# A change to a kernel

A Trainium2 kernel in raw Bass. Each change is traced through the code before it is run; then its result is given, and at the end why.

## The inputs

From the reference program:

~~~python
kernel_name = 'mk_xattn_seq_d2_seqx_r4_ddf4c1'
~~~

The reference program's inputs, by name, type and shape:

~~~text
x: float32 [4, 512, 256]
ctx_768: float32 [4, 1601, 192]
L0_xattn_Wq1: float32 [256, 1024]
L0_xattn_Wk1: float32 [256, 1024]
L0_xattn_Wv1: float32 [256, 1024]
L0_xattn_Wo1: float32 [1024, 256]
L0_xattn_bo1: float32 [256]
L0_xattn_Wq2: float32 [256, 1024]
L0_xattn_Wk2: float32 [192, 1024]
L0_xattn_Wv2: float32 [192, 1024]
L0_xattn_Wo2: float32 [1024, 256]
L0_xattn_bo2: float32 [256]
L0_xattn_Wp: float32 [256, 2048]
L0_xattn_bp: float32 [2048]
L0_xattn_Wf: float32 [1024, 256]
L0_xattn_bf: float32 [256]
L0_xattn_g1: float32 [256]
L0_xattn_b1: float32 [256]
L0_xattn_g2: float32 [256]
L0_xattn_b2: float32 [256]
L0_xattn_g3: float32 [256]
L0_xattn_b3: float32 [256]
L1_xattn_sq_w: float32 [256, 256]
L1_xattn_sk_w: float32 [256, 256]
L1_xattn_sv_w: float32 [256, 256]
L1_xattn_so_w: float32 [256, 256]
L1_xattn_so_b: float32 [256]
L1_xattn_cq_w: float32 [256, 256]
L1_xattn_ck_w: float32 [192, 256]
L1_xattn_cv_w: float32 [192, 256]
L1_xattn_co_w: float32 [256, 256]
L1_xattn_co_b: float32 [256]
L1_xattn_n1_g: float32 [256]
L1_xattn_n1_b: float32 [256]
L1_xattn_n2_g: float32 [256]
L1_xattn_n2_b: float32 [256]
L1_xattn_n3_g: float32 [256]
L1_xattn_n3_b: float32 [256]
L1_xattn_n4_g: float32 [256]
L1_xattn_n4_b: float32 [256]
L1_xattn_f1_w1: float32 [256, 1024]
L1_xattn_f1_b1: float32 [1024]
L1_xattn_f1_w2: float32 [1024, 256]
L1_xattn_f1_b2: float32 [256]
L1_xattn_f2_w1: float32 [256, 1024]
L1_xattn_f2_b1: float32 [1024]
L1_xattn_f2_w2: float32 [1024, 256]
L1_xattn_f2_b2: float32 [256]
~~~

## The kernel

This version passes the check below. Parts that the changes do not touch are left out, as marked.

~~~python
from contextlib import ExitStack
import concourse.bass as bass
from concourse import mybir
F32 = mybir.dt.float32
F32R = mybir.dt.float32r
ALU = mybir.AluOpType
ACT = mybir.ActivationFunctionType
AX = mybir.AxisListType
P = 128
B = 4
NQ = 512
DIM = 256
KT = DIM // P
# ... lines 14 to 16 left out
SC = 1601
SCP = SC + 1
HEADS = 16
FF = 1024
FT = FF // P
EPS = 1e-5
BANK = 512
class Attention:
    def __init__(self, name, layer, keys, cross):
        self.name, self.layer, self.keys, self.cross = name, layer, keys, cross
# ... lines 27 to 31 left out
        self.NG = B * self.groups_b
        self.kp = keys + keys % 2
        self.NC = -(-keys // P)
        self.NCP = -(-self.NC // 2)
        self.U = self.NCP * self.G
        self.scale = self.dh ** -0.5
        self.NB = -(-keys // BANK)
        self.blk = keys if self.NB == 1 else 402
        self.block_at = [0] if self.NB == 1 else [0, 400, 800, keys - 402]
        self.rows = self.inner // self.groups_b
    def chunk_rows(self, c):
        return min(P, self.keys - c * P)
    def pair(self, cp):
        return [c for c in (2 * cp, 2 * cp + 1) if c < self.NC]
SELF0 = Attention("self0", 0, NQ, False)
CROSS0 = Attention("cross0", 0, SC, True)
SELF1 = Attention("self1", 1, NQ, False)
CROSS1 = Attention("cross1", 1, SC, True)
VECTORS = [("L0_xattn_bo1", 2), ("L0_xattn_bo2", 2), ("L0_xattn_bp", 16), ("L0_xattn_bf", 2),
           ("L0_xattn_g1", 2), ("L0_xattn_b1", 2), ("L0_xattn_g2", 2), ("L0_xattn_b2", 2),
           ("L0_xattn_g3", 2), ("L0_xattn_b3", 2), ("L1_xattn_so_b", 2), ("L1_xattn_co_b", 2),
           ("L1_xattn_n1_g", 2), ("L1_xattn_n1_b", 2), ("L1_xattn_n2_g", 2), ("L1_xattn_n2_b", 2),
           ("L1_xattn_n3_g", 2), ("L1_xattn_n3_b", 2), ("L1_xattn_n4_g", 2), ("L1_xattn_n4_b", 2),
           ("L1_xattn_f1_b1", 8), ("L1_xattn_f1_b2", 2), ("L1_xattn_f2_b1", 8), ("L1_xattn_f2_b2", 2)]
VEC_AT, _n = {}, 0
for _name, _w in VECTORS:
    VEC_AT[_name] = _n
    _n += _w
NVEC = _n
def words(ap):
    return ap.bitcast(F32) if ap.dtype == F32R else ap
class Program:
    def __init__(self, nc, ins, out, keep):
        self.nc, self.ins, self.out, self.keep = nc, ins, out, keep
        self.phase_sems, self.old_sems, self.handles, self.old_handles = ExitStack(), ExitStack(), [], []
        def dram(name, shape, dt):
            return nc.dram_tensor(name, shape, dt, kind="Internal").ap()
        self.x = dram("x_scratch", [B, P, KT, NQ], F32)
        self.q, self.k, self.v, self.o = {}, {}, {}, {}
        for a in (SELF0, CROSS0, SELF1, CROSS1):
            self.q[a.name] = [dram(f"q_{p}_{a.name}", [a.NG, a.rows, NQ], F32) for p in ("hi", "lo")]
# ... lines 73 to 78 stand in the diff
        self.ident = self.sbuf("ident", [P, P], F32)
        self.den_pick = self.sbuf("den_pick", [P, 4], F32)
    def sbuf(self, name, shape, dt):
        return self.keep.enter_context(self.nc.sbuf_tensor(name, shape, dt))
    def sem(self, name):
        handle = self.phase_sems.enter_context(self.nc.semaphore(name))
        self.handles.append(handle)
        return handle
    def start_phase(self):
        self.old_sems.close()
        self.old_sems, self.old_handles = self.phase_sems, self.handles
        self.phase_sems, self.handles = ExitStack(), []
    def clear_old(self, pool):
        for handle in self.old_handles:
            pool.sem_clear(handle)
    def vcol(self, name, t):
        at = VEC_AT[name] + t
        return self.vec[:, at:at + 1]
def setup_phase(pr):
    nc = pr.nc
    pr.start_phase()
    vec_loaded, const_step = pr.sem("vec_loaded"), pr.sem("const_step")
    with ExitStack() as st:
        block = st.enter_context(nc.Block())
        @block.sync
        def _(sp):
            sp.dma_start(pr.vec[:], pr.ins["vec"]).then_inc(vec_loaded, 16)
            sp.wait_ge(vec_loaded, 16)
        @block.gpsimd
        def _(pool):
            nc.gpsimd.memset(pr.ones[:], 1.0)
            nc.gpsimd.memset(pr.mean_ones[:], 1.0 / DIM)
            nc.gpsimd.memset(pr.ident[:], 0.0).then_inc(const_step, 1)
            nc.gpsimd.memset(pr.den_pick[:], 0.0).then_inc(const_step, 1)
            pool.wait_ge(const_step, 2)
            nc.gpsimd.affine_select(out=pr.ident[:], in_=pr.ident[:], compare_op=ALU.not_equal, fill=1.0,
                                    base=0, pattern=[[-1, P]], channel_multiplier=1).then_inc(const_step, 1)
            nc.gpsimd.affine_select(out=pr.den_pick[:], in_=pr.den_pick[:], compare_op=ALU.not_equal, fill=1.0,
                                    base=-16, pattern=[[-32, 4]], channel_multiplier=1).then_inc(const_step, 1)
            pool.wait_ge(const_step, 4)
def project_phase(pr, name, after=None, ff=None, attn=None, x_in=None, x_out=None):
# ... lines 120 to 124 left out
    cross = a is not None and a.cross
    qt = a.inner // P if attn else 0
    kcols = ([(0, NQ)] if not cross else [(0, 402), (402, 400), (802, 400), (1202, 400)]) if attn else []
    vhalf = a.inner // min(a.inner, BANK) if attn else 0
    vw = a.inner // vhalf if attn else 0
    NV = a.NC if attn else 0
    AHEAD = {("mean", 0), ("var", 0), ("scale", 0), ("shift", 0), ("after", 0), ("after", 1), ("residual", 0)}
    prologue = [("after", 0), ("after", 1), ("residual", 0)] * bool(after)
    prologue += [("mean", 0), ("var", 0), ("scale", 0), ("shift", 0)]
    qs = [("q", m) for m in range(qt)]
    ks = [("k", m) for m in range(qt * len(kcols))]
    vs = [("v", ch) for ch in range(NV)]
    kvs = sorted(ks + vs, key=lambda step: (step[1] + 0.5) / len(ks if step[0] == "k" else vs))
    gates = [("gate", m) for m in range(FT)] + [("gate_end", 0)]
    outs = [("out", m) for m in range(KT)]
    if ff and attn and cross:
        order = (gates[:1] + [("context", 0)] + gates[1:] + outs + [("after", 0), ("mean", 1), ("swap_x", 0)]
                 + ks[:2] + [("var", 1), ("after", 1)] + ks[2:4] + [("scale", 1)] + ks[4:6] + [("shift", 1)]
                 + ks[6:] + [("residual", 0)] + qs + [("mean", 0)] + vs[:3] + [("var", 0)] + vs[3:6]
                 + [("scale", 0)] + vs[6:8] + [("shift", 0)] + vs[8:])
    elif ff and attn:
        order = (gates + outs + [("after", 0), ("mean", 1), ("swap_x", 0), ("var", 1), ("after", 1),
                                 ("scale", 1), ("shift", 1), ("residual", 0)] + qs[:1] + [("mean", 0)] + qs[1:]
                 + ks[:1] + [("var", 0)] + ks[1:] + vs[:2] + [("scale", 0), ("shift", 0)] + vs[2:])
    elif attn and cross:
        order = ([("swap_x", 0)] + qs[:4] + [("context", 0)] + qs[4:] + [("after", 0), ("after", 1),
                 ("residual", 0)] + kvs[:2] + [("mean", 0)] + kvs[2:5] + [("var", 0)] + kvs[5:8] + [("scale", 0)]
                 + kvs[8:10] + [("shift", 0)] + kvs[10:])
    elif attn:
        order = ([("swap_x", 0)] + qs[:4] + [("mean", 0)] + qs[4:6] + [("var", 0)] + qs[6:] + kvs[:5]
                 + [("scale", 0)] + kvs[5:] + [("shift", 0)])
    else:
        order = gates + [("after", 0)] + outs + [("swap_x", 0), ("after", 1), ("residual", 0), ("mean", 0),
                                                 ("var", 0), ("scale", 0), ("shift", 0)]
# ... lines 159 to 166 left out
    NAB = 2 if after else 4
    NSPLIT = qt * (1 + len(kcols))
    SPL = 4
    VPL = 4 if cross and ff else 2
# ... lines 171 to 177 left out
    def sem(what):
        return pr.sem(f"{name}_{what}")
    w_raw = [sem(f"w_raw{s}") for s in range(5 + bool(ff) + geglu)]
    w_hi, w_split = sem("w_hi"), sem("w_split")
    x_loaded, o_loaded, x_stored = sem("x_loaded"), sem("o_loaded"), sem("x_stored")
    ctx_loaded, ctx_hi_done, ctx_split = sem("ctx_loaded"), sem("ctx_hi_done"), sem("ctx_split")
    d_tile, d_read, a_tile, a_read = sem("d_tile"), sem("d_read"), sem("a_tile"), sem("a_read")
    r_tile, r_read = sem("r_tile"), sem("r_read")
    HALVES = [slice(0, NQ // 2), slice(NQ // 2, NQ)]
    centred = sem("centred")
    squared, inverted, rooted, scaled = sem("squared"), sem("inverted"), sem("rooted"), sem("scaled")
    z_hi_done, z_done = sem("z_hi_done"), sem("z_done")
    u_hi, u_lo, hi_done = sem("u_hi"), sem("u_lo"), sem("hi_done")
    split_stored = [sem(f"split_stored{s}") for s in range(SPL)]
    pad_done = sem("pad_done")
    v_stored = [sem(f"v_stored{s}") for s in range(VPL)]
    with ExitStack() as st:
        def sb(what, shape, dt=F32):
            return st.enter_context(nc.sbuf_tensor(f"{name}_{what}", shape, dt))
# ... lines 197 to 230 left out
        ps = st.enter_context(nc.psum_tensor(f"{name}_ps", [P, 8, BANK], F32))
        pieces, split_by = [], {}
        for which, hi, lo, p, t, n in weights:
            src = pr.ins[which].rearrange("(t p) n -> p t n", p=p)
            for_context = cross and which in attn[4:6]
            step = 1 if for_context else max(1, 1024 // n)
# ... lines 237 to 254 left out
        block = st.enter_context(nc.Block())
        def product3(out, w, wsl, y, ysl, kts):
            n = 0
            for kt in range(kts):
                for wi, yi in ((0, 0), (0, 1), (1, 0)):
                    last = nc.tensor.matmul(out, w[wi][(slice(None), kt) + wsl], y[yi][(slice(None), kt) + ysl],
# ... lines 261 to 263 left out
        def product5(out, x_, xsl, y, ysl):
# ... lines 265 to 268 left out
            for n, (p_, r_) in enumerate(pairs):
                last = nc.tensor.matmul(out, p_[:, xsl], r_[:, ysl], start=(n == 0), stop=(n == 4))
# ... lines 271 to 277 left out
        def _(sp):
            def load_x(b):
                sp.dma_start(x_from[:], x_in[bass.ds(b, 1)].rearrange("b p t n -> (b p) t n")).then_inc(x_loaded, 16)
# ... lines 281 to 290 left out
            def store_split(b, step, d, scr, m, c0, w):
                n = split_no[step]
                sp.wait_ge(d_read, 1 + d_count(b, d) + 1)
# ... lines 294 to 296 left out
            def element(b, steps, more):
                d = ac = 0
                if after and more:
                    sp.wait_ge(r_read, KT * (b + 1))
                    load_x(b + 1)
                for kind, m in steps:
                    if kind == "swap_x":
                        if x_out is not None:
                            sp.wait_ge(d_read, 1 + d_count(b, d))
                            sp.dma_start(x_out[bass.ds(b, 1)].rearrange("b p t n -> (b p) t n"), x[:])\
                                .then_inc(x_stored, 16)
                        elif more:
                            sp.wait_ge(d_read, 1 + d_count(b, d))
                            load_x(b + 1)
                    elif (kind, m) == ("after", 1) and more > 1:
                        sp.wait_ge(r_tile, KT * (b + 2))
                        load_o(b + 2)
                    elif kind == "context":
                        if more:
                            sp.wait_ge(ctx_split, b + 1)
# ... lines 317 to 321 left out
                    elif kind == "v":
                        sp.wait_ge(a_read, 1 + b * NA + ac + vhalf)
                        r = a.chunk_rows(m)
                        dst = pr.v[a.name][bass.ds(b * a.groups_b, a.groups_b), 0:r, m, :]
# ... lines 326 to 357 left out
        def _(pool):
            pr.clear_old(pool)
            if attn and a.layer == 1:
                pad = v_sb[:].rearrange("p s (h m) -> p (s h) m", m=32)
                nc.gpsimd.memset(pad[:, :, 16:32], 0.0).then_inc(pad_done, 1)
                pool.wait_ge(pad_done, 1)
                nc.gpsimd.memset(pad[:, :, 16:17], 1.0).then_inc(pad_done, 1)
        @block.tensor
        def _(pe):
            def element(b, steps):
# ... lines 368 to 376 left out
                def statistic(src):
                    out = d_bank()
                    for kt in range(KT):
                        last = nc.tensor.matmul(out, pr.mean_ones[:], src[:, kt, :],
                                                start=(kt == 0), stop=(kt == KT - 1))
                    last.then_inc(d_tile, 1)
                for kind, m in steps:
# ... lines 384 to 403 left out
                    elif kind == "gate":
# ... lines 405 to 407 left out
                        g0 = FF * geglu + m * P
# ... lines 409 to 417 left out
                    elif kind in ("q", "k", "v"):
                        pe.wait_ge(w_split, len(pieces))
                        if kind == "q" or not cross:
                            pe.wait_ge(z_done, ln_no(last_ln(), b) + 1)
                            src = z[-1]
# ... lines 423 to 427 left out
                        elif kind == "k":
                            t, c0, w = k_place(m)
                            rows, cols, out = slice(t * P, (t + 1) * P), slice(c0, c0 + w), d_bank()[:, 0:w]
                            if cross:
                                last = product5(out, wk, rows, c, cols)
                            else:
                                last = product3(out, wk, (rows,), src, (cols,), KT)
                            last.then_inc(d_tile, 1)
                        else:
                            r = a.chunk_rows(m)
                            for hf in range(vhalf):
                                rows, cols = slice(m * P, m * P + r), slice(hf * vw, (hf + 1) * vw)
                                out = a_bank()[0:r, 0:vw]
                                if cross:
                                    last = product5(out, c, rows, wv, cols)
# ... lines 443 to 627 left out
def attend_phase(pr, name, a):
    nc = pr.nc
    pr.start_phase()
    G, M, NC, NCP, U, NG, KP, NB, S = a.G, a.M, a.NC, a.NCP, a.U, a.NG, a.kp, a.NB, a.keys
    wide = a.layer == 0
    SLOTS = 3 if a.cross else 4
    RC = SLOTS
    IH = 4 * NB
    NI = IH * G
# ... lines 637 to 639 left out
    E = NC * G
    MXB, SCB = (3, 3) if a.cross else (4, 2)
# ... lines 642 to 654 left out
    if wide and NCP > 2:
        RECIP_AT = [DEN_AT + 2 + k for k in range(4)]
        DIVIDE_AT = RECIP_AT[3] + 1
    elif wide:
        RECIP_AT, DIVIDE_AT = [DEN_AT + 2, DEN_AT + 4, DEN_AT + 4, DEN_AT + 5], DEN_AT + 5
    else:
        DIVIDE_AT = DEN_AT + 2
    HIGH_AT = DIVIDE_AT + 1
# ... lines 663 to 670 left out
    def sem(what):
        return pr.sem(f"{name}_{what}")
    loaded = [sem(f"loaded{r}") for r in range(SLOTS)]
    loaded2 = [sem(f"loaded_second{r}") for r in range(SLOTS)]
    zeros_set, first_zeros, ones_set = sem("zeros_set"), sem("first_zeros"), sem("ones_set")
    item_done, item_read, max_done = sem("item_done"), sem("item_read"), sem("max_done")
    row_done, row_copied = sem("row_done"), sem("row_copied")
    st_done, exp_done, pv_done, pv_copied = sem("st_done"), sem("exp_done"), sem("pv_done"), sem("pv_copied")
    pool_sum, dve_sum, merged = sem("pool_sum"), sem("dve_sum"), sem("merged")
    den_done, den_copied, inverted, divided = sem("den_done"), sem("den_copied"), sem("inverted"), sem("divided")
    spread = sem("spread")
    aux_read = den_copied if wide else divided
    o_hi_done, o_lo_done = sem("o_hi_done"), sem("o_lo_done")
    o_stored = [sem(f"o_stored{s}") for s in range(SLOTS)]
    with ExitStack() as st:
        def sb(what, shape, dt=F32):
            return st.enter_context(nc.sbuf_tensor(f"{name}_{what}", shape, dt))
        MR = 64 if wide else 96
        ROWS = 65 if wide else P
        kst = [sb(f"k_stack{r}", [P, G, KP], F32R) for r in range(SLOTS)]
        qst = [sb(f"q_stack{r}", [P, G, NQ], F32R) for r in range(SLOTS)]
# ... lines 692 to 694 left out
        prob = sb("prob", [P, RC, G, 2, BANK])
        blk_max = sb("blk_max", [P, SLOTS, G, 4, NB])
        row_max = sb("row_max", [P, SLOTS, G, 4, 1]) if NB > 1 else blk_max
# ... lines 698 to 700 left out
        if wide:
            den = sb("den", [P, SLOTS, NQ])
        else:
            inv_cols = sb("inv_cols", [P, SLOTS, 4 * G])
        o_full = sb("o_full", [P, SLOTS, NQ])
        o_hi, o_lo = sb("o_hi", [P, SLOTS, NQ], F32R), sb("o_lo", [P, SLOTS, NQ], F32R)
        mx = st.enter_context(nc.psum_tensor(f"{name}_mx", [P, MXB, BANK], F32))
        sc = st.enter_context(nc.psum_tensor(f"{name}_sc", [P, SCB, BANK], F32))
        pv = st.enter_context(nc.psum_tensor(f"{name}_pv", [P, BANK], F32))
        aux = st.enter_context(nc.psum_tensor(f"{name}_aux", [P, BANK], F32))
        block = st.enter_context(nc.Block())
# ... lines 712 to 732 left out
        def _(sp):
            def load(q, c):
                r, one = c % SLOTS, bass.ds(SLOTS * q + c, 1)
                k_hi, k_lo = (t[one].rearrange("g (h r) s -> r (g h) s", h=G) for t in pr.k[a.name])
                q_hi, q_lo = (t[one].rearrange("g (h r) s -> r (g h) s", h=G) for t in pr.q[a.name])
                if wide:
                    moves = [(kst[r][0:64], k_hi), (kst[r][64:128], k_lo), (qst[r][0:64], q_hi),
                             (qst[r][64:128], q_hi), (k2[r][0:64], k_hi), (q2[r][0:64], q_lo)]
                else:
                    moves = [(kst[r][16 * n:16 * n + 16], (k_hi, k_lo)[n % 2]) for n in range(4)]
                    moves += [(qst[r][16 * n:16 * n + 16], (q_hi, q_lo)[n // 2]) for n in range(4)]
                vs = pr.v[a.name][one].rearrange("g p c m -> (g p) c m")
                full = S // P
                moves.append((v[r][:, 0:full, :], vs[:, 0:full, :]))
                if full < NC:
                    rows = a.chunk_rows(full)
                    moves.append((v[r][0:rows, full:NC, :], vs[0:rows, full:NC, :]))
                assert len(moves) == NLOAD + NLOAD2
                for m, (dst, src) in enumerate(moves):
                    sp.dma_start(words(dst), src).then_inc(loaded[r] if m < NLOAD else loaded2[r], 16)
            def store(q, c):
                r, i = c % SLOTS, SLOTS * q + c
                sp.wait_ge(o_lo_done, i + 1)
                for dst, src in zip(pr.o[a.name], (o_hi, o_lo)):
                    sp.dma_start(dst[bass.ds(i, 1)].rearrange("i p n -> (i p) n"), words(src[:, r, :]))\
                        .then_inc(o_stored[r], 16)
            def main(q, c, n):
                if n != 0:
                    sp.wait_ge(pv_done, (SLOTS * q + c) * NC)
                if n is None or n + SLOTS - 1 < NG:
                    load(q, c + SLOTS - 1)
                if exists(n, LOW_AT // U):
                    store(q, c - LOW_AT // U)
            for stored in o_stored:
                sp.sem_inc(stored, 1)
            for g in range(SLOTS - 1):
                load(0, g)
            groups(sp, main, SLOTS - 1)
            for g in range(NG - LOW_AT // U, NG):
                store(g // SLOTS, g % SLOTS)
            for r in range(SLOTS):
                sp.wait_ge(o_stored[r], 1 + 32 * len(range(r, NG, SLOTS)))
        @block.gpsimd
        def _(pool):
            pr.clear_old(pool)
            for r in range(SLOTS):
                if not wide and r == 0:
                    pool.wait_ge(first_zeros, 2)
                elif not wide:
                    nc.gpsimd.memset(kst[r][64:P].bitcast(F32), 0.0).then_inc(zeros_set, 1)
                    nc.gpsimd.memset(qst[r][64:P].bitcast(F32), 0.0).then_inc(zeros_set, 1)
                    pool.wait_ge(zeros_set, 2 * r)
                nc.gpsimd.memset(k2[r][MR:MR + 1].bitcast(F32), 1.0).then_inc(ones_set, 1)
                pool.wait_ge(ones_set, r + 1)
            def main(q, c, n):
                i = SLOTS * q + c
                for m, (cp, h) in enumerate(pool_sums):
                    pool.wait_ge(exp_done, i * E + chunk_step(cp, h + 1, 0))
                    if cp == 1:
                        if n != 0:
                            pool.wait_ge(merged, (i - 1) * G + h + 1)
                        other = prob_of(c, 0, h)
                    else:
                        pool.wait_ge(pool_sum, i * len(pool_sums) + m - G + 1)
                        other = prob_sum[:, h]
                    nc.gpsimd.tensor_tensor(prob_sum[:, h], prob_of(c, cp, h), other, ALU.add)\
                        .then_inc(pool_sum, 1)
                    if NCP == 2:
                        pool.wait_ge(pool_sum, i * len(pool_sums) + m + 1)
                        if n != 0:
                            pool.wait_ge(den_done, i)
                        nc.gpsimd.tensor_tensor(chunk_sum[:, h, :], prob_sum[:, h, 0, :], prob_sum[:, h, 1, :],
                                                ALU.add).then_inc(merged, 1)
            if wide:
                groups(pool, main, 1)
        @block.tensor
        def _(pe):
            def item(q, c, n, m):
# ... lines 811 to 813 left out
                rows = P if wide else 96
                h, t, at = m // IH, m % IH // NB, a.block_at[m % NB]
                if not (n == 0 and m < MXB):
                    pe.wait_ge(item_read, i * NI + m - MXB + 1)
                nc.tensor.matmul(mx[:, (c * NI + m) % MXB, 0:a.blk], qst[r][0:rows, h, t * P:(t + 1) * P],
                                 kst[r][0:rows, h, at:at + a.blk], start=True, stop=True)\
                    .then_inc(item_done, 1)
            def row(q, c, h, n, dens):
                r, i = c % SLOTS, SLOTS * q + c
                if NB > 1:
                    pe.wait_ge(max_done, i * G + h + 1)
                else:
                    pe.wait_ge(item_read, i * NI + (h + 1) * IH)
# ... lines 827 to 830 left out
                for t in range(4):
                    last = nc.tensor.transpose(aux[0:1, t * P:(t + 1) * P], row_max[:, r, h, t], pr.ident[:])
                last.then_inc(row_done, 1)
            def scores(q, c, u, k, n):
                r, cp, h = c % SLOTS, u // G, u % G
                ch, e = 2 * cp + k, chunk_step(cp, h, k)
                rows, k0 = a.chunk_rows(ch), ch * P
                if not (n == 0 and e < SCB):
                    pe.wait_ge(exp_done, (SLOTS * q + c) * E + e - SCB + 1)
                out = sc[0:rows, (c * E + e) % SCB, :]
                if wide:
                    nc.tensor.matmul(out, kst[r][:, h, k0:k0 + rows], qst[r][:, h, :], start=True, stop=False)
                nc.tensor.matmul(out, k2[r][0:ROWS, h, k0:k0 + rows], q2[r][0:ROWS, h, :],
                                 start=not wide, stop=True).then_inc(st_done, 1)
            def values(q, c, j):
                r, i, cp = c % SLOTS, SLOTS * q + c, j // 2
                pe.wait_ge(exp_done, i * E + min(NC, 2 * cp + 2) * G)
                if j == 0 and not (isinstance(i, int) and i == 0):
                    pe.wait_ge(pv_copied, i)
                rows = a.chunk_rows(j)
                for h in range(G):
                    last = nc.tensor.matmul(pv[h * M:(h + 1) * M, :], v[r][0:rows, j, h * M:(h + 1) * M],
                                            prob_of(c, cp, h)[0:rows, j % 2, :],
                                            start=(j == 0), stop=(j == NC - 1))
                last.then_inc(pv_done, 1)
            def denominators(q, c, rows_before):
# ... lines 857 to 861 left out
                if wide:
                    pe.wait_ge(merged, (i + 1) * G)
                    for h in range(G):
                        last = nc.tensor.matmul(aux[h * M:(h + 1) * M, :], pr.ones[:, 0:M],
                                                chunk_sum[:, h, :], start=True, stop=True)
                else:
                    pe.wait_ge(pv_copied, i + 1)
                    for t in range(4):
                        last = nc.tensor.matmul(aux[:, t * G:(t + 1) * G], o_full[:, r, t * P:(t + 1) * P],
                                                pr.den_pick[:], start=True, stop=True)
                last.then_inc(den_done, 1)
            def spread_inverses(q, c):
                r = c % SLOTS
                pe.wait_ge(inverted, SLOTS * q + c + 1)
                for t in range(4):
                    for h in range(G):
                        of_rows = inv_cols[:, r, t * G + h:t * G + h + 1].to_broadcast([P, M])
                        last = nc.tensor.matmul(aux[h * M:(h + 1) * M, t * P:(t + 1) * P], of_rows, pr.ident[:],
                                                start=True, stop=True)
                last.then_inc(spread, 1)
# ... lines 882 to 923 left out
            drain([(value_at(j), lambda q, c, j=j: values(q, c, j)) for j in range(NC)]
# ... lines 925 to 927 left out
        def _(act):
# ... lines 929 to 933 left out
            def exps(q, c, u, known):
                i, cp, h = SLOTS * q + c, u // G, u % G
                back, cpb = -((cp - RC) // NCP), (cp - RC) % NCP
                if exists(known, back):
                    act.wait_ge(pv_done, (i - back) * NC + min(NC, 2 * cpb + 2))
# ... lines 939 to 944 left out
                for k, ch in enumerate(a.pair(cp)):
                    rows, e = a.chunk_rows(ch), chunk_step(cp, h, k)
                    act.wait_ge(st_done, i * E + e + 1)
                    nc.scalar.activation(prob_of(c, cp, h)[0:rows, k, :], sc[0:rows, (c * E + e) % SCB, :],
                                         ACT.Exp, scale=a.scale).then_inc(exp_done, 1)
            def raw_copy(q, c):
                i = SLOTS * q + c
                act.wait_ge(pv_done, (i + 1) * NC)
                nc.scalar.copy(o_full[:, c % SLOTS, :], pv[:]).then_inc(pv_copied, 1)
            def den_copy(q, c):
                i = SLOTS * q + c
                act.wait_ge(den_done, i + 1)
                nc.scalar.copy(den[:, c % SLOTS, :], aux[:]).then_inc(den_copied, 1)
            def high_part(q, c):
                i = SLOTS * q + c
                act.wait_ge(divided, i + 1)
                if not (isinstance(i, int) and i < SLOTS):
                    act.wait_ge(o_stored[c % SLOTS], 1 + 32 * (q + c // SLOTS))
                nc.scalar.copy(o_hi[:, c % SLOTS, :], o_full[:, c % SLOTS, :]).then_inc(o_hi_done, 1)
# ... lines 964 to 981 left out
        def _(dve):
            def items(q, c, done, until):
                r, i = c % SLOTS, SLOTS * q + c
                for n in range(done, until):
                    h, t, nb = n // IH, n % IH // NB, n % NB
                    dve.wait_ge(item_done, i * NI + n + 1)
                    nc.vector.reduce_max(blk_max[:, r, h, t, nb:nb + 1], mx[:, (c * NI + n) % MXB, 0:a.blk], AX.X)\
                        .then_inc(item_read, 1)
                    if NB > 1 and n % IH == IH - 1:
                        dve.wait_ge(item_read, i * NI + n + 1)
                        nc.vector.reduce_max(row_max[:, r, h, :, 0], blk_max[:, r, h], AX.X)\
                            .then_inc(max_done, 1)
            def last_sums(q, c):
                i = SLOTS * q + c
                for n, (cp, h) in enumerate(dve_sums):
                    rows = a.chunk_rows(2 * cp)
                    dve.wait_ge(exp_done, i * E + chunk_step(cp, h + 1, 0))
                    dve.wait_ge(pool_sum, i * len(pool_sums) + len(pool_sums) - G + h + 1)
                    nc.vector.tensor_tensor(prob_sum[0:rows, h, 0, :], prob_sum[0:rows, h, 0, :],
                                            prob_of(c, cp, h)[0:rows, 0, :], ALU.add).then_inc(dve_sum, 1)
# ... lines 1002 to 1010 left out
            def invert(q, c, k):
                dve.wait_ge(den_copied, SLOTS * q + c + 1)
                piece = den[:, c % SLOTS, k * PIECE:(k + 1) * PIECE]
                nc.vector.reciprocal(piece, piece).then_inc(inverted, 1)
            def invert_columns(q, c):
                dve.wait_ge(den_done, SLOTS * q + c + 1)
                nc.vector.reciprocal(inv_cols[:, c % SLOTS, :], aux[:, 0:4 * G]).then_inc(inverted, 1)
            def divide(q, c):
                i = SLOTS * q + c
                if wide:
                    dve.wait_ge(inverted, 4 * (i + 1))
                    inv = den[:, c % SLOTS, :]
                else:
                    dve.wait_ge(spread, i + 1)
                    inv = aux[:]
                dve.wait_ge(pv_copied, i + 1)
                nc.vector.tensor_tensor(o_full[:, c % SLOTS, :], o_full[:, c % SLOTS, :], inv, ALU.mult)\
                    .then_inc(divided, 1)
            def low_part(q, c):
                i = SLOTS * q + c
                dve.wait_ge(o_hi_done, i + 1)
                if not (isinstance(i, int) and i < SLOTS):
                    dve.wait_ge(o_stored[c % SLOTS], 1 + 32 * (q + c // SLOTS))
                nc.vector.tensor_tensor(o_lo[:, c % SLOTS, :], o_full[:, c % SLOTS, :],
                                        o_hi[:, c % SLOTS, :].bitcast(F32), ALU.subtract).then_inc(o_lo_done, 1)
            steps = [(U, last_sums), (MERGE_AT, merge)] * bool(dve_sums)
            if wide:
                steps += [(at, lambda q, c, k=k: invert(q, c, k)) for k, at in enumerate(RECIP_AT)]
            else:
                steps += [(INVERT_AT, invert_columns)]
            steps += [(DIVIDE_AT, divide), (LOW_AT, low_part)]
            def main(q, c, n):
                done = 0
                for u in range(U):
                    extra = [(step, late(u, at)) for at, step in steps if late(u, at) and exists(n, late(u, at))]
                    until = items_until(u)
                    if not wide and extra and extra[0][0] is not low_part:
                        step, back = extra.pop(0)
                        step(q, c - back)
                    while extra or (done < until and n != NG - 1):
                        if done < until and n != NG - 1:
                            items(q, c + 1, done, done + 1)
                            done += 1
                        if extra:
                            step, back = extra.pop(0)
                            step(q, c - back)
            if not wide:
                for t in (kst[0], qst[0]):
                    nc.vector.memset(t[64:P].bitcast(F32), 0.0).then_inc(first_zeros, 1)
# ... lines 1060 to 1065 stand in the diff
        w0, w1 = "L0_xattn_", "L1_xattn_"
        setup_phase(pr)
        project_phase(pr, "p0", x_in=ins["x"],
                      attn=(SELF0, w0 + "g1", w0 + "b1", w0 + "Wq1", w0 + "Wk1", w0 + "Wv1"))
        attend_phase(pr, "a0", SELF0)
        project_phase(pr, "p1", x_in=ins["x"], x_out=pr.x, after=(SELF0, w0 + "Wo1", w0 + "bo1"),
                      attn=(CROSS0, w0 + "g2", w0 + "b2", w0 + "Wq2", w0 + "Wk2", w0 + "Wv2"))
        attend_phase(pr, "a1", CROSS0)
# ... lines 1074 to 1084 stand in the diff
            + ["L1_xattn_" + w for w in ("sq_w", "sk_w", "sv_w", "so_w", "cq_w", "ck_w", "cv_w", "co_w",
                                         "f1_w1", "f1_w2", "f2_w1", "f2_w2")])
def kernel(**inputs):
    import numpy as _np
    import concourse.bacc as _bacc
    from concourse import mybir as _mybir
    from concourse.bass_utils import run_bass_kernel_spmd as _run
    arr = {k: _np.asarray(v) for k, v in inputs.items()}
    def feature_major(t, p):
        return _np.ascontiguousarray(t.reshape(B, t.shape[1], -1, p).transpose(0, 3, 2, 1))
    arrays = {"x": feature_major(arr["x"], P)}
    twice = _np.r_[0:CTX, P:CTX]
    ctx = _np.zeros((B, SCP, CROWS), arr["ctx_768"].dtype)
    ctx[:, :SC] = arr["ctx_768"][:, :, twice]
    arrays["ctx"] = feature_major(ctx, P)
    arrays["vec"] = _np.ascontiguousarray(
        _np.concatenate([arr[n].reshape(w, P) for n, w in VECTORS]).T)
    for n in _WEIGHTS:
        w = arr[n]
        if n in ("L1_xattn_so_w", "L1_xattn_co_w"):
            wide = _np.zeros((HEADS, 32, DIM), w.dtype)
            wide[:, :16] = w.reshape(HEADS, 16, DIM)
            w = wide.reshape(HEADS * 32, DIM)
        if w.shape[0] == CTX:
# ... lines 1109 to 1111 left out
    ins = {n: nc.dram_tensor(n + "_in", t.shape, _mybir.dt.from_np(t.dtype), kind="ExternalInput").ap()
           for n, t in arrays.items()}
    out = nc.dram_tensor("out_x", (B, P, KT, NQ), F32, kind="ExternalOutput").ap()
# ... lines 1115 to 1117 left out
    return _np.ascontiguousarray(got.transpose(0, 3, 2, 1).reshape(B, NQ, DIM))
~~~

## The check

Each version is built for the chip and then run in the instruction-level simulator with its race detector on. The run must end, and the outputs must be finite and agree with the reference within bounds. A version can fail by a data race, a semaphore race, a deadlock, NaN or inf, wrong values, a read of memory that it has not written, or a refusal by the build. The simulator fills memory that was never written with NaN and refuses most reads of bytes that still belong to an earlier tile.

## Change 1, to the kernel above

~~~diff
--- before.py
+++ after.py
@@ -73,6 +73,8 @@
             self.k[a.name] = [dram(f"k_{p}_{a.name}", [a.NG, a.rows, a.kp], F32) for p in ("hi", "lo")]
             self.v[a.name] = dram(f"v_{a.name}", [a.NG, P, a.NC, P], F32)
             self.o[a.name] = [dram(f"o_{p}_{a.name}", [a.NG, P, NQ], F32) for p in ("hi", "lo")]
+        self.maxima = [dram(f"maxima{n}", [P, 32], F32) for n in range(2)]
+        self.inverse = [dram(f"inverse{n}", [4, NQ], F32) for n in range(2)]
         self.vec = self.sbuf("vectors", [P, NVEC], F32)
         self.ones = self.sbuf("ones", [P, P], F32)
         self.mean_ones = self.sbuf("mean_ones", [P, P], F32)
@@ -1060,6 +1062,292 @@
             items(0, 0, 0, NI)
             groups(dve, main, 1)
             drain(steps)
+def attend_narrow(pr, name, a):
+    nc = pr.nc
+    pr.start_phase()
+    NC, KP, S, NB, NG = a.NC, a.kp, a.keys, a.NB, a.NG
+    SLOTS = 3 if a.cross else 4
+    RC = 4
+    PAIRS = 2 * 4 * NB
+    NI = 2 * PAIRS
+    E = 4 * NC
+    MXB, SCB = 4, 3
+    LEAD = 4 if a.cross else 5
+    OS = 3
+    T = NG * NC
+    HALF = NQ // 2
+    LAST = a.chunk_rows(NC - 1)
+    NV = 1 + (LAST < P)
+    BACK = 1 if a.cross else 2
+    INVERT_AT = NC + 4 if a.cross else 2 * NC
+    HIGH_AT = NC + 10 if a.cross else 3 * NC
+    def pairs_by(tau):
+        return min(NG * PAIRS, -(-PAIRS * (NC + LEAD + tau + 1) // NC))
+    def sem(what):
+        return pr.sem(f"{name}_{what}")
+    loaded = [sem(f"loaded{s}") for s in range(SLOTS)]
+    v_loaded = [sem(f"v_loaded{s}") for s in range(SLOTS)]
+    fill_set, minus_set, filled, pad_set = sem("fill_set"), sem("minus_set"), sem("filled"), sem("pad_set")
+    item_done, item_read, max_done, turned = sem("item_done"), sem("item_read"), sem("max_done"), sem("turned")
+    max_stored, row_loaded = ([sem(f"{what}{n}") for n in range(2)] for what in ("max_stored", "row_loaded"))
+    st_done, exp_done, pv_done, pv_copied = sem("st_done"), sem("exp_done"), sem("pv_done"), sem("pv_copied")
+    den_loaded, inv_loaded = ([sem(f"{what}{s}") for s in range(OS)] for what in ("den_loaded", "inv_loaded"))
+    inverted, inv_stored, divided = sem("inverted"), sem("inv_stored"), sem("divided")
+    o_hi_done, o_lo_done = sem("o_hi_done"), sem("o_lo_done")
+    o_stored = [sem(f"o_stored{s}") for s in range(OS)]
+    with ExitStack() as st:
+        def sb(what, shape, dt=F32):
+            return st.enter_context(nc.sbuf_tensor(f"{name}_{what}", shape, dt))
+        kst = [sb(f"k_stack{s}", [P, 2, KP], F32R) for s in range(SLOTS)]
+        qst = [sb(f"q_stack{s}", [P, 2, NQ], F32R) for s in range(SLOTS)]
+        v = [sb(f"v{s}", [P, NC, P]) for s in range(SLOTS)]
+        prob = sb("prob", [P, RC, 4, BANK])
+        blk_max = sb("blk_max", [P, 2, 16, NB]) if NB > 1 else None
+        row_max = sb("row_max", [P, 2, 32])
+        row_turned = sb("row_turned", [P, 2, 32])
+        o_full = sb("o_full", [P, OS, NQ])
+        den, inv = sb("den", [P, OS, 16]), sb("inv", [P, OS, NQ])
+        o_hi, o_lo = sb("o_hi", [P, OS, NQ], F32R), sb("o_lo", [P, OS, NQ], F32R)
+        mx = st.enter_context(nc.psum_tensor(f"{name}_mx", [P, MXB, BANK], F32))
+        sc = st.enter_context(nc.psum_tensor(f"{name}_sc", [P, SCB, BANK], F32))
+        pv = st.enter_context(nc.psum_tensor(f"{name}_pv", [P, BANK], F32))
+        block = st.enter_context(nc.Block())
+        fill = prob[0:32].rearrange("p c h n -> p (c h n)")[:, 0:2 * KP].rearrange("p (j s) -> p j s", j=2)
+        def item_of(g):
+            i, m = divmod(g, NI)
+            j, m = divmod(m, NI // 2)
+            t, m = divmod(m, 2 * NB)
+            return i, j, t, m // 2, m % 2
+        @block.sync
+        def _(sp):
+            def load_kq(n):
+                s = n % SLOTS
+                if n >= SLOTS:
+                    sp.wait_ge(st_done, (n - SLOTS + 1) * E)
+                k_hi, k_lo = (t[n].rearrange("(j x) s -> x j s", j=2) for t in pr.k[a.name])
+                q_hi, q_lo = (t[n].rearrange("(j x) s -> x j s", j=2) for t in pr.q[a.name])
+                for part, (k_, q_) in enumerate(((k_hi, q_hi), (k_lo, q_hi), (k_hi, q_lo))):
+                    sp.dma_start(words(kst[s][part:P:4]), k_).then_inc(loaded[s], 16)
+                    sp.dma_start(words(qst[s][part:P:4]), q_).then_inc(loaded[s], 16)
+            def load_v(n):
+                s, vs, full = n % SLOTS, pr.v[a.name][n], NC - (LAST < P)
+                if n >= SLOTS:
+                    sp.wait_ge(pv_done, 2 * (n - SLOTS + 1) * NC)
+                sp.dma_start(v[s][:, 0:full, :], vs[:, 0:full, :]).then_inc(v_loaded[s], 16)
+                if full < NC:
+                    sp.dma_start(v[s][0:LAST, full:NC, :], vs[0:LAST, full:NC, :]).then_inc(v_loaded[s], 16)
+            def store_maxima(n):
+                sp.wait_ge(turned, n + 1)
+                if n >= 2:
+                    sp.wait_ge(row_loaded[n % 2], 16 * (n // 2))
+                sp.dma_start(pr.maxima[n % 2], row_turned[:, n % 2, :]).then_inc(max_stored[n % 2], 16)
+            def load_maxima(n):
+                sp.wait_ge(max_stored[n % 2], 16 * (n // 2 + 1))
+                dst = qst[n % SLOTS][63:P:64].rearrange("p j (t b i) -> p (j t) b i", t=4, b=4)
+                src = pr.maxima[n % 2].rearrange("(b x c) i -> x c b i", x=4, c=8)
+                sp.dma_start(words(dst), src[0:2]).then_inc(row_loaded[n % 2], 16)
+            def load_sums(n):
+                sp.wait_ge(pv_copied, n + 1)
+                sp.dma_start(den[:, n % OS, :], o_full[16:P:32, n % OS, :].rearrange("h (x i) -> h x i", x=32))\
+                    .then_inc(den_loaded[n % OS], 16)
+            def store_inverses(n):
+                sp.wait_ge(inverted, n + 1)
+                if n >= 2:
+                    sp.wait_ge(inv_loaded[(n - 2) % OS], 16 * ((n - 2) // OS + 1))
+                sp.dma_start(pr.inverse[n % 2].rearrange("h (x i) -> (h x) i", x=32), den[:, n % OS, :])\
+                    .then_inc(inv_stored, 16)
+            def load_inverses(n):
+                sp.wait_ge(inv_stored, 16 * (n + 1))
+                if n >= OS:
+                    sp.wait_ge(divided, n - OS + 1)
+                sp.dma_start(inv[:, n % OS, :], pr.inverse[n % 2].rearrange("(h u) n -> h u n", u=1)
+                             .to_broadcast([4, 32, NQ])).then_inc(inv_loaded[n % OS], 16)
+            def store(n):
+                sp.wait_ge(o_lo_done, n + 1)
+                for dst, src in zip(pr.o[a.name], (o_hi, o_lo)):
+                    sp.dma_start(dst[n], words(src[:, n % OS, :])).then_inc(o_stored[n % OS], 16)
+            def at(step, n):
+                if 0 <= n < NG:
+                    step(n)
+            for n in range(SLOTS - 1):
+                load_kq(n)
+                load_v(n)
+            store_maxima(0)
+            load_maxima(0)
+            for i in range(NG + BACK + 1):
+                if a.cross:
+                    if i:
+                        at(load_kq, i + SLOTS - 1)
+                    at(load_sums, i - 1)
+                    if i:
+                        at(load_v, i + SLOTS - 1)
+                    at(store_inverses, i - 1)
+                    at(load_inverses, i - 1)
+                    at(store_maxima, i + 1)
+                    at(load_maxima, i + 1)
+                    at(store, i - 1)
+                else:
+                    at(store_maxima, i + 1)
+                    at(store_inverses, i - 2)
+                    at(load_maxima, i + 1)
+                    at(load_inverses, i - 2)
+                    if i or SLOTS - 1 + i < SLOTS:
+                        at(load_kq, i + SLOTS - 1)
+                    at(load_sums, i - 1)
+                    if i or SLOTS - 1 + i < SLOTS:
+                        at(load_v, i + SLOTS - 1)
+                    at(store, i - 3)
+            if not a.cross:
+                store(NG - 1)
+            for s in range(OS):
+                sp.wait_ge(o_stored[s], 32 * len(range(s, NG, OS)))
+        @block.gpsimd
+        def _(pool):
+            pr.clear_old(pool)
+            nc.gpsimd.memset(fill, 0.0).then_inc(fill_set, 1)
+            pool.wait_ge(fill_set, 1)
+            nc.gpsimd.memset(fill[0:2], -1.0).then_inc(minus_set, 1)
+            nc.gpsimd.memset(row_max[:], 0.0).then_inc(pad_set, 1)
+            def divide(i):
+                pool.wait_ge(pv_copied, i + 1)
+                pool.wait_ge(inv_loaded[i % OS], 16 * (i // OS + 1))
+                nc.gpsimd.tensor_tensor(o_full[:, i % OS, :], o_full[:, i % OS, :], inv[:, i % OS, :], ALU.mult)\
+                    .then_inc(divided, 1)
+            def low_part(i):
+                pool.wait_ge(o_hi_done, i + 1)
+                nc.gpsimd.tensor_tensor(o_lo[:, i % OS, :], o_full[:, i % OS, :],
+                                        o_hi[:, i % OS, :].bitcast(F32), ALU.subtract).then_inc(o_lo_done, 1)
+            for i in range(NG):
+                divide(i)
+                low_part(i)
+        @block.tensor
+        def _(pe):
+            def maxima(p0, p1):
+                for g in range(2 * p0, 2 * p1):
+                    i, j, t, nb, r = item_of(g)
+                    if g % NI == 0:
+                        pe.wait_ge(loaded[i % SLOTS], 16 * 6 * (i // SLOTS + 1))
+                    if g == 0:
+                        pe.wait_ge(filled, 16 * 5 * SLOTS)
+                    if g >= MXB:
+                        pe.wait_ge(item_read, g - MXB + 1)
+                    rows, at = slice(64 * r, 64 * r + 63), a.block_at[nb]
+                    nc.tensor.matmul(mx[:, g % MXB, 0:a.blk], qst[i % SLOTS][rows, j, t * P:(t + 1) * P],
+                                     kst[i % SLOTS][rows, j, at:at + a.blk], start=True, stop=True)\
+                        .then_inc(item_done, 1)
+            def scores(i, ch, j):
+                if ch == 0 and j == 0:
+                    pe.wait_ge(row_loaded[i % 2], 16 * (i // 2 + 1))
+                keys = a.chunk_rows(ch)
+                for r in range(2):
+                    e = i * E + 4 * ch + 2 * j + r
+                    if e >= SCB:
+                        pe.wait_ge(exp_done, e - SCB + 1)
+                    rows = slice(64 * r, 64 * r + 64)
+                    nc.tensor.matmul(sc[0:keys, e % SCB, :], kst[i % SLOTS][rows, j, ch * P:ch * P + keys],
+                                     qst[i % SLOTS][rows, j, :], start=True, stop=True).then_inc(st_done, 1)
+            def values(tau, half):
+                i, ch = divmod(tau, NC)
+                keys, cols = a.chunk_rows(ch), slice(half * HALF, (half + 1) * HALF)
+                if ch == 0:
+                    cols = slice(0, NQ)
+                    if half == 1:
+                        return
+                if ch == 0 and half == 0:
+                    pe.wait_ge(v_loaded[i % SLOTS], 16 * NV * (i // SLOTS + 1))
+                    if i:
+                        pe.wait_ge(pv_copied, i)
+                if half == 0:
+                    pe.wait_ge(exp_done, 4 * (tau + 1))
+                for h in range(4):
+                    last = nc.tensor.matmul(pv[32 * h:32 * h + 32, cols], v[i % SLOTS][0:keys, ch, 32 * h:32 * h + 32],
+                                            prob[0:keys, tau % RC, h, cols],
+                                            start=(ch == 0), stop=(ch == NC - 1 and half == 1))
+                last.then_inc(pv_done, 2 if ch == 0 else 1)
+            maxima(0, pairs_by(-1))
+            for tau in range(T):
+                i, ch = divmod(tau, NC)
+                p0, p1 = pairs_by(tau - 1), pairs_by(tau)
+                cut = p0 + (p1 - p0 + 1) // 2
+                scores(i, ch, 0)
+                maxima(p0, cut)
+                if tau:
+                    values(tau - 1, 0)
+                scores(i, ch, 1)
+                maxima(cut, p1)
+                if tau:
+                    values(tau - 1, 1)
+            values(T - 1, 0)
+            values(T - 1, 1)
+        @block.scalar
+        def _(act):
+            def fill_rows():
+                act.wait_ge(minus_set, 1)
+                for s in range(SLOTS):
+                    act.dma_start(words(kst[s][63:P:64]), fill[0:2]).then_inc(filled, 16)
+                    for r in range(2):
+                        zero = fill[2:17]
+                        act.dma_start(words(kst[s][64 * r + 3:64 * r + 60:4]), zero).then_inc(filled, 16)
+                        act.dma_start(words(qst[s][64 * r + 3:64 * r + 60:4]), zero[:, :, 0:NQ]).then_inc(filled, 16)
+                act.wait_ge(filled, 16 * 5 * SLOTS)
+            def raw_copy(i):
+                act.wait_ge(pv_done, 2 * (i + 1) * NC)
+                if i >= OS:
+                    act.wait_ge(o_lo_done, i - OS + 1)
+                nc.scalar.copy(o_full[:, i % OS, :], pv[:]).then_inc(pv_copied, 1)
+            def high_part(i):
+                act.wait_ge(divided, i + 1)
+                if i >= OS:
+                    act.wait_ge(o_stored[i % OS], 32 * (i // OS))
+                nc.scalar.copy(o_hi[:, i % OS, :], o_full[:, i % OS, :]).then_inc(o_hi_done, 1)
+            fill_rows()
+            for tau in range(T):
+                i, ch = divmod(tau, NC)
+                if ch == 1 and i:
+                    raw_copy(i - 1)
+                if tau >= HIGH_AT and (tau - HIGH_AT) % NC == 0:
+                    high_part((tau - HIGH_AT) // NC)
+                if tau >= RC:
+                    act.wait_ge(pv_done, 2 * (tau - RC + 1))
+                keys = a.chunk_rows(ch)
+                for m in range(4):
+                    e = 4 * tau + m
+                    act.wait_ge(st_done, e + 1)
+                    nc.scalar.activation(prob[0:keys, tau % RC, m, :], sc[0:keys, e % SCB, :],
+                                         ACT.Exp, scale=a.scale).then_inc(exp_done, 1)
+            raw_copy(NG - 1)
+            for i in range((T - 1 - HIGH_AT) // NC + 1, NG):
+                high_part(i)
+        @block.vector
+        def _(dve):
+            def turn(i):
+                dve.wait_ge(item_read, (i + 1) * NI)
+                if NB > 1:
+                    nc.vector.reduce_max(row_max[:, i % 2, 0:16], blk_max[:, i % 2], AX.X).then_inc(max_done, 1)
+                    dve.wait_ge(max_done, i + 1)
+                if i >= 2:
+                    dve.wait_ge(max_stored[i % 2], 16 * (i // 2))
+                nc.vector.transpose(row_turned[:, i % 2, :], row_max[:, i % 2, :]).then_inc(turned, 1)
+            def invert(i):
+                dve.wait_ge(den_loaded[i % OS], 16 * (i // OS + 1))
+                nc.vector.reciprocal(den[:, i % OS, :], den[:, i % OS, :]).then_inc(inverted, 1)
+            def blocks(g0, g1):
+                for g in range(g0, g1):
+                    i, j, t, nb, r = item_of(g)
+                    c = 8 * r + 4 * j + t
+                    dst = blk_max[:, i % 2, c, nb:nb + 1] if NB > 1 else row_max[:, i % 2, c:c + 1]
+                    dve.wait_ge(item_done, g + 1)
+                    nc.vector.reduce_max(dst, mx[:, g % MXB, 0:a.blk], AX.X).then_inc(item_read, 1)
+                    if g % NI == NI - 1:
+                        turn(i)
+            dve.wait_ge(pad_set, 1)
+            blocks(0, 2 * pairs_by(-1))
+            for tau in range(T):
+                if tau >= INVERT_AT and (tau - INVERT_AT) % NC == 0:
+                    invert((tau - INVERT_AT) // NC)
+                blocks(2 * pairs_by(tau - 1), 2 * pairs_by(tau))
+            for i in range((T - 1 - INVERT_AT) // NC + 1, NG):
+                invert(i)
 def build(nc, ins, out):
     with ExitStack() as keep:
         pr = Program(nc, ins, out, keep)
@@ -1074,11 +1362,11 @@
         project_phase(pr, "p2", x_in=pr.x, x_out=pr.x, after=(CROSS0, w0 + "Wo2", w0 + "bo2"),
                       ff=("geglu", w0 + "g3", w0 + "b3", w0 + "Wp", w0 + "bp", w0 + "Wf", w0 + "bf"),
                       attn=(SELF1, w1 + "n1_g", w1 + "n1_b", w1 + "sq_w", w1 + "sk_w", w1 + "sv_w"))
-        attend_phase(pr, "a2", SELF1)
+        attend_narrow(pr, "a2", SELF1)
         project_phase(pr, "p3", x_in=pr.x, x_out=pr.x, after=(SELF1, w1 + "so_w", w1 + "so_b"),
                       ff=("gelu", w1 + "n2_g", w1 + "n2_b", w1 + "f1_w1", w1 + "f1_b1", w1 + "f1_w2", w1 + "f1_b2"),
                       attn=(CROSS1, w1 + "n3_g", w1 + "n3_b", w1 + "cq_w", w1 + "ck_w", w1 + "cv_w"))
-        attend_phase(pr, "a3", CROSS1)
+        attend_narrow(pr, "a3", CROSS1)
         project_phase(pr, "p4", x_in=pr.x, x_out=out, after=(CROSS1, w1 + "co_w", w1 + "co_b"),
                       ff=("gelu", w1 + "n4_g", w1 + "n4_b", w1 + "f2_w1", w1 + "f2_b1", w1 + "f2_w2", w1 + "f2_b2"))
 _WEIGHTS = (["L0_xattn_" + w for w in ("Wq1", "Wk1", "Wv1", "Wo1", "Wq2", "Wk2", "Wv2", "Wo2", "Wp", "Wf")]
~~~

### Trace

1. Diff, in order.
 - `Program.__init__`: four new DRAM scratch tensors, `maxima0/1` [128,32] and `inverse0/1` [4,512].
 - New `attend_narrow`: own semaphores, SBUF (`kst`, `qst`, `v`, `prob`, `blk_max`, `row_max`, `row_turned`, `den`, `inv`, `o_*`), PSUM `mx` 4 banks, `sc` 3, `pv` 1, and programs for sync, gpsimd, tensor, scalar and vector.
 - `build`: phases a2 (SELF1) and a3 (CROSS1) now call it.

2. Constants. The padded weights give 16 heads of width 16 in slots of 32, so four heads per group, NG = 16. SELF1: NC=4, NB=1, SLOTS=4, PAIRS=8, NI=16, E=16. CROSS1: keys 1601, NC=13, KP=1602, NB=4, blk=402, SLOTS=3, PAIRS=32, NI=64, E=52. PSUM is 4+3+1 = 8 banks, the Trainium skill's PSUM page limit exactly. Each matmul output lies in one bank.

3. Stack layout: do all contraction rows get a writer? K rows 32j+x go to partition 4x+part for part 0..2, so head 2j+r occupies 64r + 4d + part. Zero rows are 64r+3 to 64r+59 step 4, fifteen rows, matching `fill[2:17]`. Row 63 of each half of `kst` gets -1 from `fill[0:2]`. Row 63 of `qst` comes from `load_maxima`. `maxima` uses only rows 0..62, all filled, and `scores` uses 64 after waiting `row_loaded`. The fill rows are awaited through `filled` at 16*5*SLOTS, five DMAs per slot. Every row has a writer.

4. Maxima mapping. Column c = 8r+4j+t, and the 32x32 block transpose puts it at partition 32b+c, element i. The source `(b x c) i` with x=4, c=8 gives x=r and c=4j+t; the destination is (j t), b, i at query 128t+32b+i. They agree. Columns 16..31 of `row_max` are set to 0.0 before `pad_set`, which the vector queue awaits. Sound.

5. Fill storage. `fill` aliases `prob[0:32]`, needing 3204 of 8192 elements. The -1 memset waits `fill_set`; the scalar queue waits `minus_set` and then the full `filled` count before any Exp overwrites `prob`. Closed by `act.wait_ge(filled, 16 * 5 * SLOTS)`.

6. `pv` and `prob`. `values` increments `pv_done` by 2 per chunk in both cases: one increment of 2 at ch 0, two of 1 later. `raw_copy(i)` waits 2(i+1)NC. The next group's first values waits `pv_copied` i. `prob` reuse at tau=4 waits 2, the end of chunk 0; at the last tau=63 of self it waits 120, chunk 59. Counts agree.

7. Output chain. `o_full` slot reuse waits `o_lo_done` i-2, meaning group i-3 finished. `load_sums` reads it before `divide`, because `divide` waits `inv_loaded`, which follows `inverted` and `den_loaded`. `inverse[n%2]` reuse waits the load of n-2. `inv` reuse waits `divided` n-2. `o_hi` reuse waits `o_stored` at 32*(i//3). Nothing open here.

8. Self sync schedule, does it hang? Initially groups 0, 1, 2 are loaded. At i=0 the test `if i or SLOTS - 1 + i < SLOTS` is 3<4, true, so group 3 loads. PE's `pairs_by(-1)` is 18 pairs, 36 items, reaching group 2, which is loaded. Group 3 starts at pair 24 (tau=2). At i=1 `load_kq(4)` waits `st_done` 16, reached at tau=3, and is needed about tau=7. At i=2 `store_inverses(0)` waits the invert at tau=8, whose `load_sums(0)` was issued at i=1 after the tau=4/5 copy; `load_maxima(3)` follows and is needed at tau=12. At the end, i reaches 18, which covers `store(15)` only through the extra `store(NG - 1)`: i=18 gives store(15) too.

9. Correction to step 8: `range(NG + BACK + 1)` with BACK=2 is range(19), i = 0..18. At i=18 `at(store, 15)` runs, and then `store(NG - 1)` runs again. Does that break something? The second store writes the same bytes to `pr.o[...][15]` while the first may be in flight, and slot 15%3=0 would count 32*7=224 against an awaited 32*6=192. So the final wait could pass before both stores land, and the two DMAs write the same DRAM bytes with no wait between them. BACK is used only in that range, and for self it is `1 if a.cross else 2`, so 2. This is an unordered write-write overlap in a2 if the count of iterations is right.

10. Recount: NG=16, BACK=2, NG+BACK+1=19, and `range(19)` ends at 18. NG depends on `B * self.groups_b`; with G=4 and 16 heads groups_b=4, and `[P, 32]`-column work, the four-head `pv` and `inverse` [4,512] agree with it. i-3=15 is inside `0 <= n < NG`. The duplicate is real: four DMAs target group 15, two pairs writing identical addresses. The skill's DMA page states that two DMAs on one queue are not ordered. The next phase reads `o`, but only after the block.

11. Cross sync schedule. Initial loop `range(SLOTS - 1)` loads groups 0 and 1. At i=0 the guard is only `if i:`, so `load_kq(2)` and `load_v(2)` are skipped. At i=1 the call is `load_kq(1+2)` = 3. Does any other line load group 2? `load_kq` is called with 0, 1, then 3, 4, ..., so none does. PE reaches group 2 at item 128, pair 64: `pairs_by(9)` = ceil(32*27/13) = 67, `pairs_by(8)` = 64, so at tau=9 it waits `loaded[2]` at 96.

12. Who could raise `loaded[2]`? The next user of slot 2 is `load_kq(5)` at i=3. The sync queue at i=1 first stands at `load_kq(3)`, waiting `st_done` 52, which needs tau=12. PE is stopped at tau=9, with about 38 to 40 scores. Neither moves: a certain hang in a3.

13. Ranking. Step 9 comes in an earlier phase, a2. Both stores read unchanged `o_hi`/`o_lo` and write equal bytes, so no value differs. Whether the detector flags same-queue DMA writes to one DRAM range is the open point; its end wait at 192 with 224 to come is similarly loose. The hang in a3 is certain on every schedule and the values cannot cover it. The skipped group 2 load is the strongest fault, and the forecast is a deadlock, with the duplicate store as the rival race.

Verdict before the run: it deadlocks (chance of passing: 2 in 100).

### Result

The version failed with a data race.

~~~text
RaceCondition: Single-core race (core 0)
WRITE(o_hi_self1) without proper synchronization with prior op WRITE(o_hi_self1) that updates a2_o_stored0 to 176, but this WRITE only waited on a2_o_stored0 >= 160 since its last clear or decrement (64 increments before that are not counted). Both are SDMA packets (numbered per (queue, engine) ring, over the whole run, in the order their producers registered them): prior is packets on HWDGE queue of SP (qSPDynamicHW) engines 0,1,2,3,4,5,6,7,8,9,10,11,12,13,14,15 (#1460 on engine 0); current is packets on HWDGE queue of SP (qSPDynamicHW) engines 0,1,2,3,4,5,6,7,8,9,10,11,12,13,14,15 (#1462 on  [cut]
Prior Instruction I-13644 :  SP DMACopy wait:S[a2_o_lo_done]>=16 out=[dt.float32@o_hi_self1_set+983040:[[512, 128], [1, 512]]] in=[dt.float32@a2_o_hi_set:[[1536, 128], [1, 512]]] queue=qSPDynamicHW mode=Copy oob_is_err=True cce_op=AluOpType.bypass single_packet=False ant_dge_precooked=True  update:S[a2_o_stored0]+=16
Current Instruction I-13647 :  SP DMACopy wait:S[a2_o_lo_done]>=16 out=[dt.float32@o_hi_self1_set+983040:[[512, 128], [1, 512]]] in=[dt.float32@a2_o_hi_set:[[1536, 128], [1, 512]]] queue=qSPDynamicHW mode=Copy oob_is_err=True cce_op=AluOpType.bypass single_packet=False ant_dge_precooked=True  update:S[a2_o_stored0]+=16
~~~

## Trying a fix

Steps 9 and 10: I-13644 and I-13647 both write offset 983040 of `o_hi_self1`, 15*128*512, group 15; only `a2_o_stored0` >= 160 is covered, the first store reaches 176. Remove the extra `store(NG - 1)`. Steps 11 and 12's missing group 2 load needs the `if i:` guards removed.

~~~diff
--- before.py
+++ after.py
@@ -1177,9 +1177,7 @@
             for i in range(NG + BACK + 1):
                 if a.cross:
-                    if i:
-                        at(load_kq, i + SLOTS - 1)
+                    at(load_kq, i + SLOTS - 1)
                     at(load_sums, i - 1)
-                    if i:
-                        at(load_v, i + SLOTS - 1)
+                    at(load_v, i + SLOTS - 1)
                     at(store_inverses, i - 1)
                     at(load_inverses, i - 1)
@@ -1198,6 +1196,4 @@
                         at(load_v, i + SLOTS - 1)
                     at(store, i - 3)
-            if not a.cross:
-                store(NG - 1)
             for s in range(OS):
                 sp.wait_ge(o_stored[s], 32 * len(range(s, NG, OS)))
~~~

Self still stores group 15 once, at i=18, and its slot ends at the awaited 192. Cross now loads groups 0 and 1, then 2 at i=0, into an unused slot; group 3 follows at i=1 after `st_done` 52. Counts stay in line with their waits. The risk is a fault peculiar to a3, which the first message hid, in values or in ordering. Chance of passing: 86 in 100.

The patched version passed the check.

The pass shows that a2 and a3 now end without a race or a hang; the patched version was not run on a chip. The patch cures the duplicate and gives up nothing that the change needs. The two hunks were tested only together, so the a3 hang and its cure are argued from the code. For a2, `BACK` of 1 with the tail `store(NG - 1)` kept would also store each group once.

## Why change 1 failed

Two DMA writes on the SP queue to the same bytes need a wait between them, even with equal data; the race message gives this. In a2 the last trip, i = 18, runs `at(store, i - 3)` for group 15, and the tail `store(NG - 1)` repeats it without waiting for the first store's `o_stored`. Before the change, `attend_phase` drained only `range(NG - LOW_AT // U, NG)`, the groups its loop had likely not stored.

Equal bytes corrupt nothing. Yet the Trainium skill's DMA page says that DMAs sharing a semaphore can fill each other's count, so on a chip the phase could end early.

The trace in hindsight. Steps 9 and 10 reached the real cause with the right numbers. Step 13 ranked it wrongly. It set the fault aside because both stores "write equal bytes" and called same-queue detection "the open point". Yet step 10 had cited the DMA page that a shared queue gives no order, and the stated check lists a data race as a failure of its own, apart from wrong values. `build` runs `attend_narrow(pr, "a2", SELF1)` before a3, and the duplicate lies on every schedule, so it is met first.

The a3 hang of steps 11 and 12 follows from the code: `load_kq(2)` is never called. No run showed it, and the patched version calls it at i = 0.

Step 8 is wrong in two places. It first took the second `store(15)` as coverage, which step 9 corrected. It also put pair 24 at tau=2, but `pairs_by(2)` is 24, so that pair is issued at tau=3.

To carry over. When the trips or the prologue of a software-pipelined loop change, list the first and last trips and check that each group is loaded and stored exactly once, tail calls included. A repeated DMA write with no wait between is a race here even if the bytes are equal, and such a race in an earlier phase is met before a certain hang in a later one.
